# A change to a kernel

A Trainium2 kernel in raw Bass. Each change is traced through the code before it is run; then its result is given, and at the end why.

## The inputs

From the reference program:

~~~python
kernel_name = 'mk_prb_d4_jaxref_r8_4963f0'
~~~

The reference program's inputs, by name, type and shape:

~~~text
L0_attn_hidden_states: float32 [2, 2048, 128]
L0_attn_in_proj_w: float32 [128, 512]
L0_attn_conv_w: float32 [256, 4]
L0_attn_conv_b: float32 [256]
L0_attn_x_proj_w: float32 [256, 96]
L0_attn_dt_proj_w: float32 [64, 256]
L0_attn_dt_proj_b: float32 [256]
L0_attn_dt_ln_w: float32 [64]
L0_attn_b_ln_w: float32 [16]
L0_attn_c_ln_w: float32 [16]
L0_attn_A_log: float32 [256, 16]
L0_attn_D_skip: float32 [256]
L0_attn_out_proj_w: float32 [256, 128]
L0_attn_input_ln_w: float32 [128]
L0_attn_pre_moe_ln_w: float32 [128]
L0_attn_gate_w: float32 [128, 512]
L0_attn_up_w: float32 [128, 512]
L0_attn_down_w: float32 [512, 128]
L0_ffn_gate_w: float32 [32, 128]
L0_ffn_expert_gate: float32 [32, 64, 128]
L0_ffn_expert_up: float32 [32, 64, 128]
L0_ffn_expert_down: float32 [32, 128, 64]
L0_ffn_shared_gate_w: float32 [64, 128]
L0_ffn_shared_up_w: float32 [64, 128]
L0_ffn_shared_down_w: float32 [128, 64]
L1_attn_attention_mask: int32 [4, 512]
L1_attn_Wk: float32 [128, 128]
L1_attn_bk: float32 [128]
L1_attn_Wka: float32 [128, 128]
L1_attn_bka: float32 [128]
L1_attn_Wv: float32 [128, 128]
L1_attn_bv: float32 [128]
L1_attn_gamma: float32 [128]
L1_attn_beta: float32 [128]
L1_ffn_router_w: float32 [128, 4]
L1_ffn_router_b: float32 [4]
L1_ffn_load_balancer: float32 [4]
L1_ffn_sw_w1: float32 [128, 512]
L1_ffn_sw_w3: float32 [128, 512]
L1_ffn_sw_w2: float32 [512, 128]
L1_ffn_me_eq_w: float32 [128, 128]
L1_ffn_me_eq_b: float32 [128]
L1_ffn_me_wv: float32 [128, 128]
L1_ffn_me_bv: float32 [128]
L1_ffn_me_wo: float32 [128, 128]
L1_ffn_me_bo: float32 [128]
L1_ffn_me_c1w: float32 [128, 256]
L1_ffn_me_c1b: float32 [256]
L1_ffn_me_c2w: float32 [256, 128]
L1_ffn_me_c2b: float32 [128]
L1_ffn_ce_syn_w: float32 [128, 128]
L1_ffn_ce_syn_b: float32 [128]
L1_ffn_ce_wv: float32 [128, 128]
L1_ffn_ce_bv: float32 [128]
L1_ffn_ce_wo: float32 [128, 128]
L1_ffn_ce_bo: float32 [128]
L1_ffn_ce_n1g: float32 [128]
L1_ffn_ce_n1b: float32 [128]
L1_ffn_ce_f1w: float32 [128, 256]
L1_ffn_ce_f1b: float32 [256]
L1_ffn_ce_f2w: float32 [256, 128]
L1_ffn_ce_f2b: float32 [128]
L1_ffn_ce_n2g: float32 [128]
L1_ffn_ce_n2b: float32 [128]
L1_ffn_ce_gen_w: float32 [128, 128]
L1_ffn_ce_gen_b: float32 [128]
L1_ffn_ml_w1: float32 [128, 512]
L1_ffn_ml_b1: float32 [512]
L1_ffn_ml_w2: float32 [512, 128]
L1_ffn_ml_b2: float32 [128]
L2_attn_qkv_w: float32 [384, 128]
L2_attn_proj_w: float32 [128, 128]
L2_attn_proj_b: float32 [128]
L2_attn_curvature: float32 [1, 4, 1, 1]
L2_ffn_weight: float32 [128, 128]
L3_attn_Wq: float32 [128, 128]
L3_attn_bq: float32 [128]
L3_attn_Wk: float32 [128, 128]
L3_attn_bk: float32 [128]
L3_attn_Wv: float32 [128, 128]
L3_attn_bv: float32 [128]
L3_attn_Wo: float32 [128, 128]
L3_attn_bo: float32 [128]
L3_ffn_Wq: float32 [128, 512]
L3_ffn_Wkv: float32 [128, 1024]
L3_ffn_Ws: float32 [128, 8]
L3_ffn_Wo: float32 [8, 64, 128]
L3_ffn_bo: float32 [8, 128]
~~~

## The kernel

This version passes the check below. Parts that the changes do not touch are left out, as marked.

~~~python
from contextlib import ExitStack, contextmanager
import numpy as np
import concourse.bass as bass
from concourse import mybir
F32 = mybir.dt.float32
BF16 = mybir.dt.bfloat16
ALU = mybir.AluOpType
ACT = mybir.ActivationFunctionType
AX = mybir.AxisListType
B, S, D = 2, 2048, 128
T = B * S
CH = 512
NC = T // CH
CPB = S // CH
# ... lines 15 to 19 left out
        self.at, n = {}, 0
# ... lines 21 to 56 left out
class Scope:
# ... lines 58 to 70 left out
    def sb(self, name, shape, dt=F32):
        return self.stack.enter_context(self.nc.sbuf_tensor(f"{self.name}_{name}", shape, dt))
    def ps(self, name, shape, dt=F32):
        return self.stack.enter_context(self.nc.psum_tensor(f"{self.name}_{name}", shape, dt))
    def sem(self, name):
        self.sems.append(self.nc.alloc_semaphore(f"{self.name}_{name}"))
        return self.sems[-1]
def wait(eng, sem, value, alone=None):
    eng.wait_ge(sem, value)
    if alone is not None:
        eng.sem_inc(alone, 1)
class Steps:
    def __init__(self, eng, sem):
        self.eng, self.sem, self.base, self.k = eng, sem, 0, 0
# ... lines 85 to 90 left out
        base = self.base + self.k
# ... lines 92 to 95 left out
        self.base, self.k = base + n * per, 0
def load(nc, name, pairs):
    with Scope(nc, name) as sc:
        loaded = sc.sem("loaded")
        with nc.Block() as block:
            @block.sync
            def _(sp):
                for dst, src in pairs:
                    sp.dma_start(dst, src).then_inc(loaded, 16)
                sp.wait_ge(loaded, 16 * len(pairs))
# ... lines 106 to 111 left out
        ps = sc.ps("ps", [128, NC * CH])
# ... lines 113 to 115 left out
        act_waits, dve_waits = sc.sem("act_waits"), sc.sem("dve_waits")
# ... lines 117 to 119 left out
            def _(pe):
                if center:
                    with pe.Fori(0, NC) as c:
                        pe.matmul(cols(ps[0:mean_w.shape[1], :], c), mean_w, cols(src, c), start=True, stop=True).then_inc(mean_ready, 1)
                with pe.Fori(0, NC) as c:
                    wait(pe, squared, c + 1)
                    pe.matmul(cols(ps[0:mean_w.shape[1], :], c), mean_w, cols(sq, c), start=True, stop=True).then_inc(var_ready, 1)
# ... lines 127 to 157 left out
        ps = sc.ps("ps", [128, NC * CH])
        ready, act_done, dve_done = sc.sem("ready"), sc.sem("act_done"), sc.sem("dve_done")
        counts = {"act": 0, "dve": 0}
        before = []
# ... lines 162 to 167 left out
        def place(job, b, k):
            pad = job.get("pad", 0)
            return job["dst"][:, bass.ds(b * (S + pad) + k * CH + pad, CH)]
# ... lines 171 to 213 left out
def expert_blocks(nc, name, src, blocks, weights, dst, resid, bias=None):
# ... lines 215 to 219 left out
        w_ps, o_ps = sc.ps("w_ps", [128, 2, CH]), sc.ps("o_ps", [128, CH])
        g_sb, h_sb = sc.sb("g_sb", [128, 2, CH]), sc.sb("h_sb", [128, 2, CH])
        gate_ready, factors_ready = sc.sem("gate_ready"), sc.sem("factors_ready")
        act_done, hid_done, own = sc.sem("act_done"), sc.sem("hid_done"), sc.sem("dve_step")
        down_done, out_free, pe_waits = sc.sem("down_done"), sc.sem("out_free"), sc.sem("pe_waits")
# ... lines 225 to 278 left out
    pad, RING = K_CONV - 1, 8
    with Scope(nc, "inconv") as sc:
        ps = sc.ps("ps", [128, RING, CH])
        made, copied, conv_step, conv_done, silu_done = (sc.sem(n) for n in ("made", "copied", "conv_step", "conv_done", "silu_done"))
        def place(c, shift):
            return slice((c // CPB) * (S + pad) + (c % CPB) * CH + shift, (c // CPB) * (S + pad) + (c % CPB) * CH + shift + CH)
# ... lines 285 to 331 left out
        own, added = sc.sem("dve_step"), sc.sem("added")
# ... lines 333 to 435 left out
        g_ps, u_ps, w_ps, o_ps = (sc.ps(n, [128, CH]) for n in ("g_ps", "u_ps", "w_ps", "o_ps"))
# ... lines 437 to 442 left out
        pool_waits, dve_waits, act_waits = (sc.sem(n) for n in ("pool_waits", "dve_waits", "act_waits"))
# ... lines 444 to 523 left out
                def emit(g):
                    for n in range(NE):
                        decays(g, n)
                        if known(g, n, 1):
                            sigmoid(*at(g, n, 1))
# ... lines 529 to 536 left out
                def weigh(g, n):
                    lasting(c_copied, blk(g, n) + 2)
                    for k in range(2):
                        lasting(scanned, u(g, n, k) + 3)
                        lasting(hc_used, u(g, n, k) + 1)
                        pool.tensor_tensor(hC[:, k, :], h[:, k, :], c_sb[:, :], ALU.mult).then_inc(hc_ready, 1)
# ... lines 543 to 545 left out
                def emit(g):
                    for n in range(NE):
                        weigh(g, n)
                        if known(g, n, 1):
                            silu(*at(g, n, 1))
# ... lines 551 to 574 left out
                def keep(g, n, k):
                    wait(dve, scanned, u(g, n, k) + 3)
                    dve.tensor_copy(carry[:, n + k * D_STATE:n + k * D_STATE + 1], h[:, k, CH - 1:CH]).then_inc(carried, 1)
# ... lines 578 to 640 left out
def build(nc, io):
    Scope.ended = []
    with ExitStack() as top:
        def keep(name, shape, dt=F32):
            return top.enter_context(nc.sbuf_tensor(name, shape, dt))
# ... lines 646 to 693 left out
        mm = pe.matmul(ps[:, t * n:(t + 1) * n], src[:, t * 128:(t + 1) * 128], w, start=True, stop=True)
    return mm
def top_mask(dve, steps, score, sel, k, e, tri, gt, eq, rank):
    other = score.unsqueeze(2).to_broadcast([128, NT, e, e])
# ... lines 698 to 709 left out
        ps = sc.ps("ps", [128, T], BF16)
        own, parts_done, turned, copied = sc.sem("dve_step"), sc.sem("parts_done"), sc.sem("turned"), sc.sem("copied")
# ... lines 712 to 726 left out
            def _(pe):
                pe.wait_ge(parts_done, 1)
                for q in range(NT // per):
                    for t in range(q * per, (q + 1) * per):
                        mm = pe.transpose(ps[0:3 * e, t * 128:(t + 1) * 128], parts[:, t, :], ident_b)
                    mm.then_inc(turned, 1)
# ... lines 733 to 735 left out
        score, work = sc.sb("score", [128, NT, NE0]), sc.sb("work", [128, NT, NE0])
# ... lines 737 to 739 left out
        ps = sc.ps("ps", [128, NT * NE0])
        own, logits_ready, scored = sc.sem("dve_step"), sc.sem("logits_ready"), sc.sem("scored")
        maxed = sc.sem("maxed")
        with nc.Block() as block:
            @block.tensor
            def _(pe):
                router_logits(pe, ps, src, router, NE0).then_inc(logits_ready, 1)
            @block.scalar
            def _(act):
                act.wait_ge(logits_ready, 1)
                act.activation(score[:, :, :].rearrange("p t e -> p (t e)"), ps[:, :], ACT.Sigmoid).then_inc(scored, 1)
# ... lines 751 to 775 left out
        at = p.at["router"][0]
# ... lines 777 to 783 left out
        own, weighted, act_steps = sc.sem("dve_step"), sc.sem("weighted"), sc.sem("act_step")
# ... lines 785 to 816 left out
        top, total = sc.sb("top", [128, NT, 1]), sc.sb("total", [128, NT, 1])
        ps, b_ps = sc.ps("ps", [128, NT * NE1]), sc.ps("b_ps", [128, len(biases), NE1])
        b_sb = sc.sb("b_sb", [128, len(biases), NE1])
        biases_ready = sc.sem("biases_ready")
        own, logits_ready, shifted, exped = sc.sem("dve_step"), sc.sem("logits_ready"), sc.sem("shifted"), sc.sem("exped")
        with nc.Block() as block:
            @block.tensor
            def _(pe):
                for k, b in enumerate(biases):
                    mm = pe.matmul(b_ps[:, k, :], ones_row, b, start=True, stop=True)
                mm.then_inc(biases_ready, 1)
                router_logits(pe, ps, src, router, NE1).then_inc(logits_ready, 1)
            @block.scalar
            def _(act):
                act.wait_ge(shifted, 1)
                act.activation(ex[:, :, :], rank[:, :, :], ACT.Exp).then_inc(exped, 1)
# ... lines 833 to 854 left out
        w_ps, o_ps = sc.ps("w_ps", [128, 2, n, CH]), sc.ps("o_ps", [128, 2, CH])
        o_sb = sc.sb("o_sb", [128, 2, CH])
        spread, out_ready, out_copied = sc.sem("spread"), sc.sem("out_ready"), sc.sem("out_copied")
        own, done = sc.sem("dve_step"), sc.sem("done")
# ... lines 859 to 870 left out
            def _(act):
                for c in range(NC):
                    act.wait_ge(out_ready, c + 1)
                    if c >= 2:
                        act.wait_ge(done, c - 1)
                    act.activation(o_sb[:, c % 2, :], o_ps[:, c % 2, :], ACT.Identity, bias=bias).then_inc(out_copied, 1)
# ... lines 877 to 899 left out
        ps = sc.ps("ps", [128, 8, CH])
# ... lines 901 to 945 left out
HEADS, HD = 16, 8
N_DOT, N_HYP = 6, 4
ST = S // 128
# ... lines 949 to 952 left out
        ps = sc.ps("ps", [128, NT * n])
        made, copied = sc.sem("made"), sc.sem("copied")
        with nc.Block() as block:
            @block.tensor
            def _(pe):
                for t in range(NT):
                    mm = pe.matmul(ps[:, t * n:(t + 1) * n], src[:, t * 128:(t + 1) * 128], w, start=True, stop=True)
                    if t % per == per - 1:
                        mm.then_inc(made, 1)
            @block.scalar
            def _(act):
                for q in range(NT // per):
                    act.wait_ge(made, q + 1)
                    act.activation(dst[:, q * per:(q + 1) * per, :],
                                   ps[:, q * CH:(q + 1) * CH].rearrange("p (t n) -> p t n", n=n), ACT.Copy).then_inc(copied, 1)
# ... lines 968 to 977 left out
        turned, sq = sc.sb("turned", [128, 2, CH]), sc.sb("sq", [128, 2, CH])
# ... lines 979 to 990 left out
                def project(n):
                    j, c = steps_of[n]
                    if n >= 2:
                        pe.wait_ge(rotated, n - 1)
                    pe.matmul(a_ps[:, n % 2, :], jobs[j]["w"], cols(xn, c), start=True, stop=True)
                    pe.matmul(t_ps[:, n % 2, :], jobs[j]["ws"], cols(xn, c), start=True, stop=True).then_inc(projected, 1)
# ... lines 997 to 1093 left out
        turned_sb = sc.sb("turned", [128, 3, 2, 128], BF16)
        ps = sc.ps("ps", [128, 3, 2, 128], BF16)
        own, split, turned, copied, stored = (sc.sem(k) for k in ("dve_step", "split", "turned_", "copied", "stored"))
# ... lines 1097 to 1111 left out
            def _(pe):
                pe.wait_ge(split, 1)
                for q in range(3):
                    for k, (o, w) in enumerate(pieces):
                        mm = pe.transpose(ps[0:w, q, k, :], parts[:, q, o:o + w], ident_b)
                    mm.then_inc(turned, 1)
            @block.sync
            def _(sp):
                sp.wait_ge(copied, len(pieces))
                for q in range(3):
                    for k, (o, w) in enumerate(pieces):
                        sp.dma_start(dram[q, o:o + w, :], turned_sb[0:w, q, k, :]).then_inc(stored, 16)
                sp.wait_ge(stored, 48 * len(pieces))
Q_STACK, K_STACK = (0, 0, 0, 1, 1, 2), (0, 1, 2, 0, 1, 0)
NP = len(Q_STACK)
def load_stacks(sp, q_dst, k_dst, qd, kd, head, b, sem, rows=HD, at=0):
# ... lines 1128 to 1133 left out
def causal_pass(nc, name, loads, rows, pairs, head0, values, o_dram, z_dram, mask_b, ident_b, chain=None):
    nh = 2 * len(STEPS)
    SP_RING, P_RING = 3, 4
# ... lines 1137 to 1139 left out
        P = sc.sb("P", [128, P_RING, 2, CH])
        o_sb = sc.sb("o_sb", [128, S])
        s_ps, o_ps = sc.ps("s_ps", [128, SP_RING, 2, CH]), sc.ps("o_ps", [128, CH])
        loaded, v_ready = [sc.sem(f"loaded{hp}") for hp in range(pairs)], sc.sem("v_ready")
        scored, exped, summed = sc.sem("scored"), sc.sem("exped"), sc.sem("summed")
        o_copied, o_stored, pool_step = sc.sem("o_copied"), sc.sem("o_stored"), sc.sem("pool_step")
        alone, sp_waits = sc.sem("pool_waits"), sc.sem("sp_waits")
# ... lines 1147 to 1240 left out
def paired_pass(nc, name, loads, rows, pairs, head0, values, o_dram, z_dram, mask_b, ident_b, ext):
    nh = 2 * len(STEPS)
    SP_RING, P_RING, M_RING, PER_N = 2, 4, 3, 2
# ... lines 1244 to 1252 left out
        P = sc.sb("P", [128, P_RING, 2, CH])
        o_sb = sc.sb("o_sb", [128, 2, S])
        mu = sc.sb("mu", [128, 2, ST, CPB])
        s_ps, m_ps, o_ps = sc.ps("s_ps", [128, SP_RING, 2, CH]), sc.ps("m_ps", [128, M_RING, CH]), sc.ps("o_ps", [128, CH])
        loaded, m_loaded = [sc.sem("loaded0"), sc.sem("loaded1")], [sc.sem("m_loaded0"), sc.sem("m_loaded1")]
        v_ready, filled, cleared = sc.sem("v_ready"), sc.sem("filled"), sc.sem("cleared")
        scored, exped, summed = sc.sem("scored"), sc.sem("exped"), sc.sem("summed")
        m_scored, reduced, kept = sc.sem("m_scored"), sc.sem("reduced"), sc.sem("kept")
        o_copied, o_stored = sc.sem("o_copied"), [sc.sem("o_stored0"), sc.sem("o_stored1")]
        n_dma, m_dma = [0], [0]
        def half(c, n=64):
            return slice(64 * c, 64 * c + n)
# ... lines 1265 to 1521 left out
                def shift(n):
                    qc, _, lo = STEPS[n // 2]
                    half = n % 2
                    dve.wait_ge(logged, hp * nh + (n + 1))
                    dve.tensor_tensor(u[:, n % 4, :, lo:], u[:, n % 4, :, lo:], mb[:, qc, 2 * half:2 * half + 2, lo:],
                                      ALU.subtract).then_inc(shifted, 1)
# ... lines 1528 to 1567 left out
                def score(hp, n):
                    lo = STEPS[n // 2][2]
                    at = u[:, n % 4, :, lo:]
                    act.wait_ge(scaled, hp * nh + (n + 1))
                    steps(act.activation(at, at, ACT.Ln))
                    act.activation(at, at, ACT.Exp, scale=-1.0).then_inc(logged, 1)
# ... lines 1574 to 1591 left out
NH3, DH3, TOP3 = 8, 64, 3
def column_softmax_sums(nc, qd, kd, r_dram, xn, side_weights, side_dram):
    NHD, G, RING, E_RING, LAG = B * 16, 8, 3, 12, 11
    HALF = S // 2
    rows = NP * HD
    FIRST, LOOP = 2, 6
    N_LOOP = (NHD - FIRST) // LOOP
    with Scope(nc, "cs") as sc:
        q, k = sc.sb("q", [128, 2, S], BF16), sc.sb("k", [128, 2, S], BF16)
        E = sc.sb("E", [128, E_RING, 2, HALF])
        neg, z = sc.sb("neg", [128, 2, G, 2]), sc.sb("z", [128, 2, G, 2])
# ... lines 1603 to 1606 left out
        s_ps, r_ps, side_ps = sc.ps("s_ps", [128, RING, HALF]), sc.ps("r_ps", [128, CH]), sc.ps("side_ps", [128, CH])
# ... lines 1608 to 1610 left out
        SIDE_AT = {at + n: (kind, ((0,), (1,), (2, 3))[n]) for kind, at in enumerate((3, 7, 11)) for n in range(3)}
        loaded, r_stored = [sc.sem("loaded0"), sc.sem("loaded1")], [sc.sem("r_stored0"), sc.sem("r_stored1")]
        scored, maxed, exped = sc.sem("scored"), sc.sem("maxed"), sc.sem("exped")
        gap_ready, gap_exped, w_ready = sc.sem("gap_ready"), sc.sem("gap_exped"), sc.sem("w_ready")
        summed, r_copied, own, cleared = sc.sem("summed"), sc.sem("r_copied"), sc.sem("pool_step"), sc.sem("cleared")
# ... lines 1616 to 1618 left out
        class Segment:
# ... lines 1620 to 1627 left out
            def slot(self, t, ring, per_tile=1):
# ... lines 1629 to 1633 left out
        with nc.Block() as block:
            @block.sync
            def _(sp):
                def get(it, p):
                    head = it * 2 + p
# ... lines 1639 to 1672 left out
            def _(pe):
                def score(seg, t, h):
# ... lines 1675 to 1678 left out
                    for c in range(2):
                        half = slice(64 * c, 64 * c + 64)
# ... lines 1681 to 1695 left out
                def side(seg, e, kind, quarters):
# ... lines 1697 to 1702 left out
                    for j in quarters:
                        part = slice(j * 128, (j + 1) * 128)
# ... lines 1705 to 1708 left out
                def emit(seg):
# ... lines 1710 to 1717 left out
                last = Segment(N_LOOP - 1, LOOP)
# ... lines 1719 to 1721 left out
            def _(act):
                def emit(seg):
                    for t in seg.tiles():
# ... lines 1725 to 1732 left out
                        if t % ST in SIDE_AT and SIDE_AT[t % ST][1][-1] == 3:
                            kind, e = SIDE_AT[t % ST][0], t // ST
# ... lines 1735 to 1743 left out
            def _(pool):
# ... lines 1745 to 1754 left out
                def join(seg, n):
# ... lines 1756 to 1769 left out
                def emit(seg):
# ... lines 1771 to 1780 left out
            def _(dve):
# ... lines 1782 to 1796 left out
                def emit(seg):
                    for t in seg.tiles():
                        for h in range(2):
                            u, j, g = 2 * t + h, t % G, (t // G) % 2
                            dve.wait_ge(scored, seg.count(2 * ST, u + 1))
                            dve.tensor_reduce(neg[:, g, j, h:h + 1], s_ps[:, seg.slot(u, RING, 2), :], AX.X, ALU.max,
                                              negate=True).then_inc(maxed, 1)
# ... lines 1804 to 1813 left out
                last = Segment(N_LOOP - 1, LOOP)
                invert(last, LOOP * ST // G - 1)
                collect(last, LOOP - 1)
def embed_attention(nc, x, xn, C, W, io, qf, kf, vf):
    with Scope(nc, "l3a") as sc:
        qd = nc.dram_tensor("q3_parts", (3, 128, T), BF16).ap()
        kd = nc.dram_tensor("k3_parts", (3, 128, T), BF16).ap()
        r_dram = nc.dram_tensor("r3", (NT, S), F32).ap()
# ... lines 1822 to 1833 left out
        spread = r_dram.rearrange("e (c t) -> c e t", c=16)
# ... lines 1835 to 1838 left out
def route_top3(nc, src, router, tri, s):
    with Scope(nc, "route3") as sc:
        sel, rank = sc.sb("sel", [128, NT, NH3]), sc.sb("rank", [128, NT, NH3])
        gt, eq = (sc.sb(n, [128, NT, NH3, NH3]) for n in ("gt", "eq"))
        ps = sc.ps("ps", [128, NT * NH3])
        own, logits_ready, scored = sc.sem("dve_step"), sc.sem("logits_ready"), sc.sem("scored")
        with nc.Block() as block:
            @block.tensor
            def _(pe):
                router_logits(pe, ps, src, router, NH3).then_inc(logits_ready, 1)
            @block.scalar
            def _(act):
                act.wait_ge(logits_ready, 1)
                act.activation(s.rearrange("p t e -> p (t e)"), ps[:, :], ACT.Sigmoid).then_inc(scored, 1)
            @block.vector
            def _(dve):
                steps = Steps(dve, own)
                dve.wait_ge(scored, 1)
                top_mask(dve, steps, s, sel[:, :, :], TOP3, NH3, tri, gt[:, :, :, :], eq[:, :, :, :], rank[:, :, :])
                steps(dve.tensor_tensor(s, s, sel[:, :, :], ALU.mult))
def start_output(nc, x, s, bo, ident, acc):
    with Scope(nc, "start") as sc:
        sT = sc.sb("sT", [NH3, 2, 4, 128])
        s_ps, a_ps = sc.ps("s_ps", [128, 2, CH]), sc.ps("a_ps", [128, 2, 4, 128])
        turned, turned_sb, added = sc.sem("turned"), sc.sem("turned_sb"), sc.sem("added")
        copied = [sc.sem("copied0"), sc.sem("copied1")]
        with nc.Block() as block:
            @block.tensor
            def _(pe):
                def turn(q):
                    if q >= 2:
                        pe.wait_ge(turned_sb, q - 1)
                    for t in range(4):
                        mm = pe.transpose(s_ps[0:NH3, q % 2, t * 128:(t + 1) * 128], s[:, 4 * q + t, :], ident)
                    mm.then_inc(turned, 1)
                turn(0)
                for q in range(NT // 4):
                    if q + 1 < NT // 4:
                        turn(q + 1)
                    if q >= 2:
                        pe.wait_ge(copied[q % 2], q // 2)
                    pe.wait_ge(turned_sb, q + 1)
                    for t in range(4):
                        tile = 4 * q + t
                        pe.matmul(a_ps[:, q % 2, t, :], x[:, tile * 128:(tile + 1) * 128], ident, start=True, stop=False)
                        mm = pe.matmul(a_ps[:, q % 2, t, :], sT[:, q % 2, t, :], bo, start=False, stop=True)
                    mm.then_inc(added, 1)
            @block.vector
            def _(dve):
                for q in range(NT // 4):
                    dve.wait_ge(turned, q + 1)
                    if q >= 2:
                        dve.wait_ge(added, q - 1)
                    dve.tensor_copy(sT[:, q % 2, :, :].rearrange("p t n -> p (t n)"), s_ps[0:NH3, q % 2, :]).then_inc(turned_sb, 1)
            @block.scalar
            def _(act):
                for q in range(NT // 4):
# ... lines 1896 to 1944 stand in the diff
                def get(it, p):
                    at = bass.ds(it * DH3, DH3)
                    for c in range(2):
                        for dst, src in ((q, qd), (k, kd)):
                            sp.dma_start(dst[half(c), p, :], src[at, p * S:(p + 1) * S]).then_inc(loaded[p], 16)
                    sp.dma_start(v[:, p, :, :].rearrange("p t d -> p (t d)"),
                                 vd[bass.ds(it, 1), :, p * ST * DH3:(p + 1) * ST * DH3].rearrange("h p n -> (h p) n")).then_inc(loaded[p], 16)
                get(0, 0)
                get(0, 1)
                with sp.Fori(0, NH3 - 1) as it:
                    for p in range(2):
                        wait(sp, weighed, it * N + (p + 1) * (N // 2), sp_waits)
# ... lines 1957 to 2068 stand in the diff
                        if u == 1:
                            if not (first and quad == 0):
                                wait(pool, zs_ready, it * QUADS + quad, pool_waits)
                            pool.tensor_tensor(psum[:, :, :], P[:, (g - 1) % RING, :, :], P[:, g % RING, :, :], ALU.add).then_inc(pooled, 2)
                        else:
                            wait(pool, pooled, it * N + g, pool_waits)
                            pool.tensor_tensor(psum[:, :, :], psum[:, :, :], P[:, g % RING, :, :], ALU.add).then_inc(pooled, 1)
                        if u == UNITS - 1:
                            if not (first and quad < 2):
                                pool.wait_ge(z_ready, it * QUADS + (quad - 1))
                            wait(pool, pooled, it * N + (g + 1), pool_waits)
                            pool.tensor_tensor(zs[:, quad % 2, :], psum[:, 0, :], psum[:, 1, :], ALU.add).then_inc(zs_ready, 1)
                heads(pool, emit)
# ... lines 2082 to 2152 stand in the diff
        parts = sc.sb("parts", [128, 2, 3, T], BF16)
        rest = sc.sb("rest", [128, 4, CH])
        ps = sc.ps("ps", [128, 4, CH])
        made, high, rested, mid, low = (sc.sem(n) for n in ("made", "high", "rested", "mid", "low"))
        stored = [sc.sem("stored0"), sc.sem("stored1")]
        steps = [(j, c) for j in range(len(jobs)) for c in range(NC)]
        with nc.Block() as block:
            @block.tensor
            def _(pe):
                for n, (j, c) in enumerate(steps):
                    if n >= 4:
                        pe.wait_ge(rested, n - 3)
                    pe.matmul(ps[:, n % 4, :], jobs[j][0], cols(xn, c), start=True, stop=True).then_inc(made, 1)
            @block.scalar
            def _(act):
                def middle(n):
                    j, c = steps[n]
                    act.wait_ge(rested, n + 1)
                    act.activation(parts[:, j % 2, 1, c * CH:(c + 1) * CH], rest[:, n % 4, :], ACT.Copy).then_inc(mid, 1)
                for n, (j, c) in enumerate(steps):
                    if c == 0 and j >= 2:
                        act.wait_ge(stored[j % 2], n_stores * (j // 2))
                    act.wait_ge(made, n + 1)
                    act.activation(parts[:, j % 2, 0, c * CH:(c + 1) * CH], ps[:, n % 4, :],
                                   ACT.Copy if jobs[j][2] is None else ACT.Identity, scale=jobs[j][1],
                                   **({} if jobs[j][2] is None else dict(bias=jobs[j][2]))).then_inc(high, 1)
# ... lines 2179 to 2182 left out
            def _(dve):
                def last(n):
                    j, c = steps[n]
                    dve.wait_ge(mid, n + 1)
                    at = slice(c * CH, (c + 1) * CH)
                    dve.tensor_tensor(parts[:, j % 2, 2, at], rest[:, n % 4, :], parts[:, j % 2, 1, at], ALU.subtract).then_inc(low, 1)
                for n, (j, c) in enumerate(steps):
# ... lines 2190 to 2196 left out
                    if n >= 2:
                        last(n - 2)
# ... lines 2199 to 2220 left out
            def _(sp):
                for dst, src in pairs:
                    sp.dma_start(dst, src).then_inc(stored, 16)
                sp.wait_ge(stored, 16 * len(pairs))
# ... lines 2225 to 2229 left out
            def _(dve):
                for n, other in enumerate(others):
                    if n:
                        dve.wait_ge(added, n)
                    dve.tensor_tensor(dst[:, :], dst[:, :], other, ALU.add).then_inc(added, 1)
def mamba(nc, x, xn, C, io, wT):
    pm, pf = PACKS["m"], PACKS["f"]
    with Scope(nc, "mamba") as sc:
        pad = K_CONV - 1
        xs, zs = sc.sb("xs", [128, 2, T]), sc.sb("zs", [128, 2, T])
# ... lines 2240 to 2276 left out
def layouts(i):
# ... lines 2278 to 2313 left out
    head = np.arange(128) // HD
# ... lines 2315 to 2329 left out
    l3 = dict(a3, FWq=i["L3_ffn_Wq"], FWk=i["L3_ffn_Wkv"][:, :512], FWv=i["L3_ffn_Wkv"][:, 512:], Ws=i["L3_ffn_Ws"],
              wo2=np.concatenate([wo, wo], axis=1).transpose(1, 0, 2), bo3=i["L3_ffn_bo"])
# ... lines 2332 to 2354 left out
    for row, block, columns in ones:
# ... lines 2356 to 2369 left out
~~~

## The check

Each version is built for the chip and then run in the instruction-level simulator with its race detector on. The run must end, and the outputs must be finite and agree with the reference within bounds. A version can fail by a data race, a semaphore race, a deadlock, NaN or inf, wrong values, a read of memory that it has not written, or a refusal by the build. The simulator fills memory that was never written with NaN and refuses most reads of bytes that still belong to an earlier tile.

## Change 1, to the kernel above

~~~diff
--- before.py
+++ after.py
@@ -1896,49 +1896,51 @@
                     act.wait_ge(added, q + 1)
                     act.activation(acc[:, 4 * q:4 * q + 4, :], a_ps[:, q % 2, :, :], ACT.Copy).then_inc(copied[q % 2], 1)
 def dense_attention(nc, qd, kd, vd, s, wo2, ident, acc):
-    QUADS, UNITS, AHEAD, NEXT, RING, SLOTS = 2 * CPB, 8, 12, 2, 8, 3
-    N = QUADS * UNITS
+    QUADS, UNITS, AHEAD, NEXT, RING, SLOTS = 2 * CPB, 8, 12, 2, 16, 2
+    N, PER_MAX = QUADS * UNITS, UNITS - 2
     with Scope(nc, "da") as sc:
         q, k = sc.sb("q", [128, 2, S]), sc.sb("k", [128, 2, S])
         v = sc.sb("v", [128, 2, ST, DH3])
         P = sc.sb("P", [128, RING, 2, CH])
-        mx, neg = sc.sb("mx", [128, 2, 4, 2]), sc.sb("neg", [128, 2, 4])
-        lift = sc.sb("lift", [128, 2, CH])
+        run, top = sc.sb("run", [128, 2, 2, CH]), sc.sb("top", [128, 2, CH])
+        neg = sc.sb("neg", [128, 2, 4])
         ones_f = sc.sb("ones_f", [128, 2])
         psum, zs = sc.sb("psum", [128, 2, CH]), sc.sb("zs", [128, 2, CH])
         rz, w = sc.sb("rz", [128, 4]), sc.sb("w", [128, 2, 4])
         o_sb = sc.sb("o_sb", [128, 2, CH])
-        s_ps = sc.ps("s_ps", [128, SLOTS, 2, CH])
+        s_ps, lift = sc.ps("s_ps", [128, SLOTS, 2, CH]), sc.ps("lift", [128, 2, CH])
         o_ps, x_ps = sc.ps("o_ps", [128, CH]), sc.ps("x_ps", [128, CH])
         loaded, cleared = [sc.sem("loaded0"), sc.sem("loaded1")], sc.sem("cleared")
-        neg_ready, spread, lifted = sc.sem("neg_ready"), sc.sem("spread"), sc.sem("lifted")
-        scored, taken, exped, weighed, pooled = sc.sem("scored"), sc.sem("taken"), sc.sem("exped"), sc.sem("weighed"), sc.sem("pooled")
+        scored, copied, maxed, joined = sc.sem("scored"), sc.sem("copied"), sc.sem("maxed"), sc.sem("joined")
+        turned, neg_ready, spread, shifted = sc.sem("turned"), sc.sem("neg_ready"), sc.sem("spread"), sc.sem("shifted")
+        exped, weighed, pooled = sc.sem("exped"), sc.sem("weighed"), sc.sem("pooled")
         zs_ready, z_ready, z_read = sc.sem("zs_ready"), sc.sem("z_ready"), sc.sem("z_read")
         o_copied, y_ready, y_added = sc.sem("o_copied"), sc.sem("y_ready"), sc.sem("y_added")
         own, alone, sp_waits, pool_waits = sc.sem("dve_step"), sc.sem("dve_waits"), sc.sem("sp_waits"), sc.sem("pool_waits")
+        act_waits, pe_waits = sc.sem("act_waits"), sc.sem("pe_waits")
         N_DMA = 5
         def half(c):
             return slice(64 * c, 64 * c + 64)
-        def units(last):
-            every = [[("max", g + AHEAD), ("exp", g + NEXT), ("exp", g + NEXT + 1), ("max", g + AHEAD + 1)] for g in range(0, N, 2)]
-            return [[u for u in step if u[1] < N or not last] for step in every]
-        START = [("max", g) for g in range(AHEAD)] + [("exp", g) for g in range(NEXT)]
-        PER = sum(len(step) for step in units(False))
-        def made_by(it, last, unit):
-            place = {u: n for n, u in enumerate(u for step in units(last) for u in step)}
-            if unit in place:
-                return it * PER + (len(START) + place[unit] + 1)
-            if isinstance(it, int) and it == 0:
-                return START.index(unit) + 1
-            early = sum(units(False), []).index((unit[0], unit[1] + N))
-            return it * PER + (len(START) + early - PER + 1)
+        def reach(eng, sem, value, alone=None):
+            if not isinstance(value, int) or value > 0:
+                wait(eng, sem, value, alone)
+        def unit(it, g):
+            return it * N + g
+        def place(g):
+            return g % N // (N // 2), g % N // UNITS, g % UNITS
+        def quad_of(it, g):
+            return it * QUADS + g // UNITS
+        def maxima_before(it, g):
+            return quad_of(it, g) * PER_MAX + max(g % UNITS - 1, 0)
         def heads(eng, emit):
-            emit(0, True, False)
+            emit(0, range(-AHEAD, N, 2), N * NH3)
             with eng.Fori(1, NH3 - 1) as it:
-                emit(it, False, False)
-            emit(NH3 - 1, False, True)
-        def before(it, quad):
-            return (it, quad - 1) if quad else (it - 1, QUADS - 1)
+                emit(it, range(0, N, 2), N * NH3)
+            emit(NH3 - 1, range(0, N, 2), N)
+        def scored_in(g, limit):
+            return [x for x in (g + AHEAD, g + AHEAD + 1) if x < limit]
+        def exped_in(g, limit):
+            return [x for x in (g + NEXT, g + NEXT + 1) if 0 <= x < limit]
         with nc.Block() as block:
             @block.sync
             def _(sp):
@@ -1957,112 +1959,107 @@
                         get(it + 1, p)
             @block.tensor
             def _(pe):
-                def scores(it, n, kind, g, slot):
-                    it, g = (it, g) if g < N else (it + 1, g - N)
-                    p, quad = g // (N // 2), g // UNITS
-                    if kind == "max" and g % (N // 2) == 0:
-                        pe.wait_ge(loaded[p], (it + 1) * (16 * N_DMA))
-                    if not (isinstance(n, int) and n < SLOTS):
-                        pe.wait_ge(taken, n - (SLOTS - 1))
+                def score(it, g):
+                    p, quad, u = place(g)
+                    if g % (N // 2) == 0:
+                        pe.wait_ge(loaded[p], (it + g // N + 1) * (16 * N_DMA))
+                    reach(pe, copied, unit(it, g - SLOTS + 1))
+                    reach(pe, maxed, maxima_before(it, g - SLOTS))
                     for c in range(2):
-                        if kind == "max":
-                            tile, part = (quad % CPB) * 4 + g % UNITS // 2, 2 * (g % 2) + c
-                            mm = pe.matmul(s_ps[:, slot, c, :], q[half(c), p, tile * 128:(tile + 1) * 128],
-                                           k[half(c), p, part * CH:(part + 1) * CH], start=True, stop=True)
-                        else:
-                            kt = 2 * (g % UNITS) + c
-                            mm = pe.matmul(s_ps[:, slot, c, :], k[half(c), p, kt * 128:(kt + 1) * 128],
-                                           q[half(c), p, (quad % CPB) * CH:(quad % CPB + 1) * CH], start=True, stop=True)
+                        kt = 2 * u + c
+                        mm = pe.matmul(s_ps[:, g % SLOTS, c, :], k[half(c), p, kt * 128:(kt + 1) * 128],
+                                       q[half(c), p, (quad % CPB) * CH:(quad % CPB + 1) * CH], start=True, stop=True)
                     mm.then_inc(scored, 1)
                 def weigh(it, g):
-                    p, quad, u = g // (N // 2), g // UNITS, g % UNITS
-                    pe.wait_ge(exped, it * N + (g + 1))
-                    if u == 0 and not (isinstance(it, int) and it * QUADS + quad == 0):
-                        pe.wait_ge(o_copied, it * QUADS + quad)
+                    p, quad, u = place(g)
+                    pe.wait_ge(exped, unit(it, g + 1))
+                    if u == 0:
+                        reach(pe, o_copied, quad_of(it, g))
                     for c in range(2):
                         mm = pe.matmul(o_ps[half(c), :], v[:, p, 2 * u + c, :], P[:, g % RING, c, :], start=(u == 0), stop=(u == UNITS - 1))
                     mm.then_inc(weighed, 1)
-                def spread_maxima(it, quad):
-                    pe.wait_ge(neg_ready, it * QUADS + (quad + 1))
-                    if not (isinstance(it, int) and it * QUADS + quad < 2):
-                        pe.wait_ge(y_added, it * QUADS + (quad - 1))
+                def turn(it, g):
+                    n = quad_of(it, g)
+                    pe.wait_ge(joined, n + 1)
+                    reach(pe, shifted, (n - 1) * UNITS)
                     for t in range(4):
-                        mm = pe.transpose(x_ps[:, t * 128:(t + 1) * 128], neg[:, quad % 2, t:t + 1].to_broadcast([128, 128]), ident)
+                        at = slice(t * 128, (t + 1) * 128)
+                        mm = pe.transpose(lift[:, g // UNITS % 2, at], top[:, g // UNITS % 2, at], ident)
+                    mm.then_inc(turned, 1)
+                def spread_maxima(it, g):
+                    pe.wait_ge(neg_ready, quad_of(it, g) + 1)
+                    for t in range(4):
+                        mm = pe.transpose(lift[:, g // UNITS % 2, t * 128:(t + 1) * 128],
+                                          neg[:, g // UNITS % 2, t:t + 1].to_broadcast([128, 128]), ident)
                     mm.then_inc(spread, 1)
-                def z_sums(it, quad, last=False):
-                    if last:
-                        pe.wait_ge(y_added, it * QUADS + quad)
-                    else:
-                        pe.wait_ge(lifted, it * QUADS + (quad + 2))
-                    pe.wait_ge(zs_ready, it * QUADS + (quad + 1))
+                def z_sums(it, g):
+                    n = quad_of(it, g)
+                    reach(pe, y_added, n)
+                    pe.wait_ge(zs_ready, n + 1)
                     for t in range(4):
-                        mm = pe.matmul(x_ps[:, 2 * t:2 * t + 2], zs[:, quad % 2, t * 128:(t + 1) * 128], ones_f[:, :], start=True, stop=True)
+                        mm = pe.matmul(x_ps[:, 2 * t:2 * t + 2], zs[:, g // UNITS % 2, t * 128:(t + 1) * 128], ones_f[:, :], start=True, stop=True)
                     mm.then_inc(z_ready, 1)
-                def project(it, quad):
-                    pe.wait_ge(z_read, it * QUADS + (quad + 1))
-                    pe.wait_ge(o_copied, it * QUADS + (quad + 1))
+                def project(it, g):
+                    n = quad_of(it, g)
+                    pe.wait_ge(z_read, n + 1)
+                    pe.wait_ge(o_copied, n + 1)
                     for t in range(4):
-                        mm = pe.matmul(x_ps[:, t * 128:(t + 1) * 128], o_sb[:, quad % 2, t * 128:(t + 1) * 128],
-                                       wo2[:, bass.ds(it * 128, 128)], start=True, stop=True)
+                        mm = pe.matmul(x_ps[:, t * 128:(t + 1) * 128], o_sb[:, g // UNITS % 2, t * 128:(t + 1) * 128],
+                                       wo2[:, bass.ds((it + g // N) * 128, 128)], start=True, stop=True)
                     mm.then_inc(y_ready, 1)
-                def emit(it, first, last):
-                    if first:
-                        pe.wait_ge(cleared, 1)
-                        for n, (kind, g) in enumerate(START):
-                            if (kind, g) == ("exp", 0):
-                                spread_maxima(it, 0)
-                            scores(it, n, kind, g, n % SLOTS)
-                    n = 0
-                    for g, step in zip(range(0, N, 2), units(last)):
-                        quad, u = g // UNITS, g % UNITS
-                        lag = not (first and quad == 0)
-                        for kind, unit in step:
-                            late = 1 if n < 2 else 0
-                            scores(it, it * PER + (len(START) + n + late), kind, unit, n % SLOTS)
-                            n += 1
-                        weigh(it, g)
-                        weigh(it, g + 1)
-                        if u == 0 and lag:
-                            z_sums(*before(it, quad))
-                        if u == 2 and lag:
-                            project(*before(it, quad))
-                        if u == 4 and not (last and quad == QUADS - 1):
-                            spread_maxima(*((it, quad + 1) if quad + 1 < QUADS else (it + 1, 0)))
-                    if last:
-                        z_sums(it, QUADS - 1, True)
-                        project(it, QUADS - 1)
+                def emit(it, steps, limit):
+                    for g in steps:
+                        u = g % UNITS
+                        first = isinstance(it, int) and it == 0
+                        if u == 4 and g - 2 + AHEAD < limit:
+                            turn(it, g - 4 + UNITS)
+                        for x in scored_in(g, limit):
+                            score(it, x)
+                        if g >= 0:
+                            weigh(it, g)
+                            weigh(it, g + 1)
+                        if u == 0 and (g > 0 or not first and g == 0):
+                            z_sums(it, g - UNITS)
+                        if u == 2 and (g > 2 or not first and g == 2):
+                            project(it, g - 2 - UNITS)
+                        if u == 4 and g - 2 + AHEAD < limit:
+                            spread_maxima(it, g - 4 + UNITS)
+                pe.wait_ge(cleared, 1)
                 heads(pe, emit)
+                z_sums(NH3 - 1, N - UNITS)
+                project(NH3 - 1, N - UNITS)
             @block.scalar
             def _(act):
-                def exp(it, last, g):
-                    act.wait_ge(taken, made_by(it, last, ("exp", g)))
+                def keep(it, g):
+                    act.wait_ge(scored, unit(it, g + 1))
+                    reach(act, weighed, unit(it, g - RING + 1))
+                    reach(act, pooled, unit(it, g - RING + 1))
+                    act.activation(P[:, g % RING, :, :], s_ps[:, g % SLOTS, :, :], ACT.Copy).then_inc(copied, 1)
+                def exp(it, g):
+                    act.wait_ge(shifted, unit(it, g + 1))
                     act.activation(P[:, g % RING, :, :], P[:, g % RING, :, :], ACT.Exp).then_inc(exped, 1)
-                def copy_lift(it, quad):
-                    act.wait_ge(spread, it * QUADS + (quad + 1))
-                    act.activation(lift[:, quad % 2, :], x_ps[:, :], ACT.Copy).then_inc(lifted, 1)
-                def copy_o(it, quad):
-                    act.wait_ge(weighed, it * N + (quad + 1) * UNITS)
-                    if not (isinstance(it, int) and it * QUADS + quad < 2):
-                        act.wait_ge(y_ready, it * QUADS + (quad - 1))
-                    act.activation(o_sb[:, quad % 2, :], o_ps[:, :], ACT.Copy).then_inc(o_copied, 1)
-                def emit(it, first, last):
-                    if first:
-                        copy_lift(it, 0)
+                def copy_o(it, g):
+                    n = quad_of(it, g)
+                    act.wait_ge(weighed, unit(it, g + UNITS))
+                    reach(act, y_ready, n - 1)
+                    act.activation(o_sb[:, g // UNITS % 2, :], o_ps[:, :], ACT.Copy).then_inc(o_copied, 1)
+                def emit(it, steps, limit):
+                    for g in steps:
+                        first = isinstance(it, int) and it == 0
+                        for x in scored_in(g, limit):
+                            keep(it, x)
+                        if g % UNITS == 0 and (g > 0 or not first and g == 0):
+                            copy_o(it, g - UNITS)
+                        for x in exped_in(g, limit):
+                            exp(it, x)
+                heads(act, emit)
+                copy_o(NH3 - 1, N - UNITS)
+            @block.gpsimd
+            def _(pool):
+                def emit(it, steps, limit):
                     for g in range(N):
                         quad, u = g // UNITS, g % UNITS
-                        exp(it, last, g)
-                        if u == 1 and not (first and quad == 0):
-                            copy_o(*before(it, quad))
-                        if u == 7 and not (last and quad == QUADS - 1):
-                            copy_lift(*((it, quad + 1) if quad + 1 < QUADS else (it + 1, 0)))
-                    if last:
-                        copy_o(it, QUADS - 1)
-                heads(act, emit)
-            @block.gpsimd
-            def _(pool):
-                def emit(it, first, last):
-                    for g in range(N):
-                        quad, u = g // UNITS, g % UNITS
+                        first = isinstance(it, int) and it == 0
                         if u == 0:
                             continue
                         pool.wait_ge(exped, it * N + (g + 1))
@@ -2082,71 +2079,78 @@
             @block.vector
             def _(dve):
                 dve.memset(ones_f[:, :], 1.0).then_inc(cleared, 1)
-                steps = Steps(dve, own)
-                PER_QUAD = 1
-                def maxima(it, g, made, slot):
-                    dve.wait_ge(scored, made)
-                    dve.tensor_reduce(mx[:, g // UNITS % 2, g % UNITS // 2, g % 2:g % 2 + 1], s_ps[:, slot, :, :].rearrange("p c n -> p (c n)"),
-                                      AX.X, ALU.max, negate=True).then_inc(taken, 1)
-                def join(it, quad, made):
-                    wait(dve, taken, made, alone)
-                    if not (isinstance(it, int) and it * QUADS + quad < 2):
-                        dve.wait_ge(spread, it * QUADS + (quad - 1))
-                    dve.tensor_reduce(neg[:, quad % 2, :], mx[:, quad % 2, :, :], AX.X, ALU.min).then_inc(neg_ready, 1)
-                def shift(it, g, made, slot):
-                    quad = g // UNITS
-                    dve.wait_ge(scored, made)
+                steps_done = Steps(dve, own)
+                def maxima(it, g):
+                    u = g % UNITS
+                    if u < 2:
+                        return
+                    dve.wait_ge(scored, unit(it, g + 1))
+                    if u < 4:
+                        wait(dve, copied, unit(it, g - 1))
+                        other = P[:, (g - 2) % RING, :, :]
+                    else:
+                        wait(dve, maxed, quad_of(it, g) * PER_MAX + (u - 3))
+                        other = run[:, u % 2, :, :]
+                    dve.tensor_tensor(run[:, u % 2, :, :], s_ps[:, g % SLOTS, :, :], other, ALU.max).then_inc(maxed, 1)
+                def join(it, g):
+                    n = quad_of(it, g)
+                    wait(dve, maxed, n * PER_MAX + PER_MAX)
+                    steps_done(dve.tensor_tensor(run[:, 0, :, :], run[:, 0, :, :], run[:, 1, :, :], ALU.max))
+                    reach(dve, turned, n - 1)
+                    dve.tensor_tensor(top[:, g // UNITS % 2, :], run[:, 0, 0, :], run[:, 0, 1, :], ALU.max).then_inc(joined, 1)
+                def negate(it, g):
+                    n = quad_of(it, g)
+                    dve.wait_ge(turned, n + 1)
+                    reach(dve, spread, n - 1)
+                    dve.tensor_reduce(neg[:, g // UNITS % 2, :], lift[:, g // UNITS % 2, :].rearrange("p (t k) -> p t k", t=4),
+                                      AX.X, ALU.max, negate=True).then_inc(neg_ready, 1)
+                def shift(it, g):
                     if g % UNITS == 0:
-                        dve.wait_ge(lifted, it * QUADS + (quad + 1))
-                    if not (isinstance(it, int) and it * N + g < RING):
-                        dve.wait_ge(weighed, it * N + (g - RING + 1))
-                        dve.wait_ge(pooled, it * N + (g - RING + 1))
-                    dve.tensor_tensor(P[:, g % RING, :, :], s_ps[:, slot, :, :], lift[:, quad % 2, :].unsqueeze(1).to_broadcast([128, 2, CH]),
-                                      ALU.add).then_inc(taken, 1)
-                def weights(it, quad):
-                    dve.wait_ge(z_ready, it * QUADS + (quad + 1))
+                        dve.wait_ge(spread, quad_of(it, g) + 1)
+                    at = P[:, g % RING, :, :]
+                    dve.wait_ge(copied, unit(it, g + 1))
+                    dve.tensor_tensor(at, at, lift[:, g // UNITS % 2, :].unsqueeze(1).to_broadcast([128, 2, CH]), ALU.add).then_inc(shifted, 1)
+                def weights(it, g):
+                    n, quad = quad_of(it, g), g // UNITS % QUADS
+                    head = it + g // N
+                    dve.wait_ge(z_ready, n + 1)
                     dve.reciprocal(rz[:, :], x_ps[:, 0:8:2]).then_inc(z_read, 1)
-                    wait(dve, z_read, it * QUADS + (quad + 1), alone)
-                    p, first_tile = quad // CPB, (quad // CPB) * ST + (quad % CPB) * 4
-                    steps(dve.tensor_tensor(w[:, quad % 2, :].unsqueeze(2), rz[:, :].unsqueeze(2),
-                                            s[:, first_tile:first_tile + 4, bass.ds(it, 1)], ALU.mult))
-                def add(it, quad):
-                    dve.wait_ge(y_ready, it * QUADS + (quad + 1))
+                    wait(dve, z_read, n + 1, alone)
+                    tile = (quad // CPB) * ST + (quad % CPB) * 4
+                    steps_done(dve.tensor_tensor(w[:, quad % 2, :].unsqueeze(2), rz[:, :].unsqueeze(2),
+                                                 s[:, tile:tile + 4, bass.ds(head, 1)], ALU.mult))
+                def add(it, g):
+                    quad = g // UNITS % QUADS
+                    dve.wait_ge(y_ready, quad_of(it, g) + 1)
                     first_tile = (quad // CPB) * ST + (quad % CPB) * 4
                     for t in range(4):
                         tile = acc[:, first_tile + t, :]
                         ins = dve.scalar_tensor_tensor(out=tile, in0=x_ps[:, t * 128:(t + 1) * 128], scalar=w[:, quad % 2, t:t + 1], in1=tile,
                                                        op0=ALU.mult, op1=ALU.add)
                     ins.then_inc(y_added, 1)
-                def take(it, kind, g, made, slot):
-                    it, g = (it, g) if g < N else (it + 1, g - N)
-                    if kind == "max":
-                        maxima(it, g, made, slot)
-                        if g % UNITS == UNITS - 1:
-                            join(it, g // UNITS, made)
-                    else:
-                        shift(it, g, made, slot)
-                def emit(it, first, last):
-                    if first:
-                        for n, (kind, g) in enumerate(START):
-                            take(it, kind, g, n + 1, n % SLOTS)
-                    n = 0
-                    for g, step in zip(range(0, N, 2), units(last)):
-                        quad, u = g // UNITS, g % UNITS
-                        if u == 2 and not (first and quad == 0):
-                            weights(*before(it, quad))
-                        if u == 4 and not (first and quad == 0):
-                            add(*before(it, quad))
-                        for kind, unit in step:
-                            take(it, kind, unit, it * PER + (len(START) + n + 1), n % SLOTS)
-                            n += 1
-                    if last:
-                        weights(it, QUADS - 1)
-                        add(it, QUADS - 1)
-                def counted(it, first, last):
-                    steps.base, steps.k = (0, 0) if first else (it * (PER_QUAD * QUADS) - 1, 0)
-                    emit(it, first, last)
-                heads(dve, counted)
+                PER_HEAD = 2 * QUADS
+                def emit(it, steps, limit):
+                    first = isinstance(it, int) and it == 0
+                    if not first:
+                        steps_done.base, steps_done.k = it * PER_HEAD, 0
+                    for g in steps:
+                        u = g % UNITS
+                        lag = g >= UNITS or not first
+                        for x in scored_in(g, limit):
+                            maxima(it, x)
+                        if u == 2 and g + AHEAD < limit:
+                            join(it, g + AHEAD - 6)
+                        if u == 2 and g > 0 and lag:
+                            weights(it, g - 2 - UNITS)
+                        if u == 4 and g - 2 + AHEAD < limit:
+                            negate(it, g - 4 + UNITS)
+                        if u == 4 and g > 0 and lag:
+                            add(it, g - 4 - UNITS)
+                        for x in exped_in(g, limit):
+                            shift(it, x)
+                heads(dve, emit)
+                weights(NH3 - 1, N - UNITS)
+                add(NH3 - 1, N - UNITS)
 def project_parts(nc, name, xn, jobs):
     n_stores = 16 * len(jobs[0][3])
     with Scope(nc, name) as sc:
~~~

### Trace

1. The hunks in order.
   - Constants: RING 8→16, SLOTS 3→2, and PER_MAX=6. With QUADS=8 and UNITS=8, N=64.
   - Buffers: `mx` and SBUF `lift` go; `run` [128,2,2,512] and `top` [128,2,512] come. `lift` becomes PSUM.
   - Semaphores: `taken` and `lifted` go; `copied`, `maxed`, `joined`, `turned`, `shifted`, `act_waits`, `pe_waits` come.
   - Helpers: `reach`, `unit`, `place`, `quad_of`, `maxima_before`. `heads` now passes step ranges, and the first head starts at -12.
   - PE: `score` computes each tile once; `turn` is new; `spread_maxima` writes `lift`; `z_sums` and `project` take g.
   - ACT: `keep` copies scores to P, then `exp`, then `copy_o`.
   - Pool: only the signature of `emit` changes and `first` is derived from `it`.
   - DVE: `maxima`, `join`, `negate`, `shift`, `weights` and `add` are rewritten, with PER_HEAD=16.

2. Space in PSUM. `s_ps` takes 2·2·2 KiB, which is 4 banks; `lift` takes 2, `o_ps` 1 and `x_ps` 1. The sum is 8 banks, exactly the 8 that the Trainium skill's PSUM page gives. In SBUF, P grows from 32 to 64 KiB and the net growth is about 40 KiB. The listed tensors of this scope come to about 128 KiB, but the outer tensors are in omitted lines, so no full total can be formed.

3. Operand rules. `run` is `tensor_tensor(s_ps, P or run)`, one PSUM input and one SBUF input. `shift` takes P from SBUF and `lift` from PSUM. The skill's limit is one PSUM tensor input on VectorE, and both keep it. The transposes are fp32 to fp32. ACT writes P in SBUF. All are legal.

4. Ring of score slots, middle trip. For `score(0, 10)`: `reach(pe, copied, 9)` covers the ACT read of unit 8. `maxima_before(0, 8)` is 1·6+0=6, and unit 8 has u=0, which `maxima` skips. For g=12 the value is `maxima_before(0,10)`=6+1=7, the maximum of unit 10. Slot reuse is therefore covered for both readers.

   ACT and DVE both read the same `s_ps` slot. For u≥4, `maxima` waits on `scored` and `maxed`, while `keep` of that unit waits on `scored`, `weighed` and `pooled`. Two engines can thus read one bank and quadrant together, which the skill's PSUM page reports as a collision even for read with read. Does a line separate them? For unit 4, `maxima` waits for `scored` 5 and `maxed` 2, and `keep(4)` waits for `scored` 5. Nothing printed orders the pair. Whether the simulator reports two reads is not stated, so this stays a lesser risk.

5. P ring. `keep(0, 16)` needs `weighed`≥1 and `pooled`≥1, and DVE's read `P[(g-2)%RING]` in `maxima` of unit 2 or 3 precedes `shift` of those units on the DVE queue. `shift` completes before `exp`, which completes before `weigh`. The chain closes reuse.

6. Start of head 0, where the range is negative. `heads` calls `emit(0, range(-AHEAD, N, 2), N * NH3)`, so g = -12, -10, -8, -6, -4, -2, 0 and so on. Python gives -12 % 8 = 4, -10 % 8 = 6, -8 % 8 = 0, -6 % 8 = 2, -4 % 8 = 4.

   `join` runs at u=2: g=-6 gives `join(0, -6+12-6)`, quad 0. That is the intended first join. `turn` runs at u=4: g=-4 gives `turn(0, 0)`, quad 0, as intended. But g=-12 also has u=4. Does the guard stop it? The guard is `if u == 4 and g - 2 + AHEAD < limit`: -12-2+12 = -2, and -2 < 512 holds. It bounds only the upper end.

7. Effect on PE at g=-12. `turn(0, -8)` has n = -8//8 = -1. `pe.wait_ge(joined, 0)` is met at once, and `reach(pe, shifted, -16)` is skipped. The slot is (-8//8) % 2 = 1, so PE transposes all of `top[:, 1, :]` into `lift[:, 1, :]`. The only writer of `top[:, 1, :]` is `join` for an odd quad, first for quad 1 at g=2. No memset exists in this scope for `top`; the only one is on `ones_f`. This read has no earlier write under that name.

8. Effect on DVE at g=-12. `maxima(0, 0)` and `maxima(0, 1)` return because u<2. Then `if u == 4 and g - 2 + AHEAD < limit: negate(it, g - 4 + UNITS)` runs as `negate(0, -8)`: `dve.wait_ge(turned, 0)` passes, and `reach(dve, spread, -2)` is skipped. It reads `lift[:, 1, :]` directly after the memset, while PE still has to see `cleared`. Nothing has filled `lift` by then, and it writes `neg[:, 1, :]`.

9. The same pair is also unordered. PE's transpose waits only for `cleared`, and the DVE reduce only for `turned`≥0. They touch one bank with nothing between them. PE's `spread_maxima(0, -8)` waits for `neg_ready`≥0 and reads `neg[:, 1, :]`, again unordered with the DVE write.

10. Later counts. The stray trip leaves `turned`, `neg_ready` and `spread` one too high. At g=-4, `negate(0, 0)` waits `turned`≥1, already met by the stray increment, so it may read `lift[:, 0, :]` before the real `turn(0, 0)`. `shift(0, 0)` waits `spread`≥1, also already met. The fault does not heal after the start.

11. Remaining guards. `z_sums`, `project`, `weights` and `add` all demand g>0 in head 0, and `copy_o` likewise; `weigh` demands g≥0, and `exped_in` filters x≥0. Only `turn`, `spread_maxima` and `negate` lack a lower bound. In the last head, limit 64 stops them at g=60 (70<64 is false), after g=52 (62<64) handled quad 7. That end closes. For `steps_done`, each head makes 8 joins and 8 weights. Head 0 makes joins for quads 0–7, plus quad 0 of head 1 at g=58 (58+12-6=64), and 7 weights: 9+7=16=PER_HEAD. The reset is right.

12. Weighing. The stray trip at g=-12 is certain on every schedule. The first bytes touched wrongly are `lift[:, 1, :]` by DVE and `top[:, 1, :]` by PE, neither written before in this scope. The same trip holds an unordered PE/DVE pair on `lift`, a race which is the close alternative, depending on which check reports first. The ACT/DVE read pair of step 4 ranks below both. The forecast is a failure at the unwritten read, with the race as runner-up.

Verdict before the run: it reads memory that it has not written, or goes out of bounds (chance of passing: 3 in 100).

### Result

The version failed with a data race.

~~~text
PsumBankConflict: PSUM bank conflict (core 0): PE WRITE(da_lift) and the earlier DVE READ(da_lift) both use PSUM bank 5, partitions 0-31, and nothing orders them: the earlier instruction is DVE instruction #5073 and engine PE is only synchronized with DVE instructions through #5072.
Prior Instruction I-33795 : DVE TensorReduce wait:S[da_turned]>=0 out=[dt.float32@da_neg_set+4:[[8, 128], [1, 4]]] in=[dt.float32@da_lift_set+512:[[1024, 128], [128, 4], [1, 128]]] op=AluOpType.max axis=AxisListType.X negate=True  update:S[da_neg_ready]++1
Current Instruction I-29251 :  PE Matmult wait:S[da_joined]>=0 out=[dt.float32@da_lift_set+512:[[1024, 128], [1, 128]]] in=[dt.float32@consts_set+352:[[565, 128], [1, 128]], dt.float32@da_top_set+512:[[1024, 128], [1, 128]]] start_tensor_calc=True stop_tensor_calc=True is_transpose=True tile_size=(128, 128) tile_position=(0, 0) 
~~~

## Trying a fix

Steps 6 to 9 found it: DVE #5073 (`da_turned`>=0) and PE's `da_lift` write in bank 5 (`da_joined`>=0) belong to the g=-12 trip. All three guards need the lower bound 4 - UNITS. Step 4's unordered `s_ps` readers need a `copied` wait in `maxima`.

~~~diff
--- before.py
+++ after.py
@@ -2012,5 +2012,5 @@
                         u = g % UNITS
                         first = isinstance(it, int) and it == 0
-                        if u == 4 and g - 2 + AHEAD < limit:
+                        if u == 4 and g >= 4 - UNITS and g - 2 + AHEAD < limit:
                             turn(it, g - 4 + UNITS)
                         for x in scored_in(g, limit):
@@ -2023,5 +2023,5 @@
                         if u == 2 and (g > 2 or not first and g == 2):
                             project(it, g - 2 - UNITS)
-                        if u == 4 and g - 2 + AHEAD < limit:
+                        if u == 4 and g >= 4 - UNITS and g - 2 + AHEAD < limit:
                             spread_maxima(it, g - 4 + UNITS)
                 pe.wait_ge(cleared, 1)
@@ -2086,4 +2086,5 @@
                         return
                     dve.wait_ge(scored, unit(it, g + 1))
+                    dve.wait_ge(copied, unit(it, g + 1))
                     if u < 4:
                         wait(dve, copied, unit(it, g - 1))
@@ -2143,5 +2144,5 @@
                         if u == 2 and g > 0 and lag:
                             weights(it, g - 2 - UNITS)
-                        if u == 4 and g - 2 + AHEAD < limit:
+                        if u == 4 and g >= 4 - UNITS and g - 2 + AHEAD < limit:
                             negate(it, g - 4 + UNITS)
                         if u == 4 and g > 0 and lag:
~~~

The first `turn`, `negate` and `spread_maxima` now run at g=-4 for quad 0, so their counts start at 1 and match every wait. The added wait puts ACT's read of a score slot before DVE's. It closes no cycle: `keep` of unit g+13 needs only units through g-3 weighed and pooled. Left-out lines, the SBUF total and a same-engine hazard hidden by the early stop remain as risks, though the printed counts agree. Chance of passing: 80 in 100.

The patched version passed the check.

The run confirms that this patch clears the reported conflict; it was not run on a chip. The three bounds cure the fault and give up nothing wanted. The added `copied` wait ends the overlap of ACT's and DVE's reads of one slot, and holds `maxima` behind the P ring. Alternatively, `keep` could wait on `maxed` for units with u≥2.

## Why change 1 failed

The deciding rule is in the message and on the skill page on PSUM: two engines on one bank and quadrant need an order. Before the change a separate `START` list under `if first:` made the first scores, so no guard met a negative g. The kernel could also fail on a chip: it does not arbitrate the bank, overlapping accesses raise `PSUM_COLLISION`, and the surplus counts permit wrong maxima (not run).

The trace in hindsight. Steps 6 to 10 found the cause and step 9 the reported pair; step 12 ranked it wrongly. It assumed that the check for unwritten reads would report first. Raw Bass scopes reuse memory: other scopes allocate `ps` as `[128, NC * CH]`, 16 KiB per partition, all eight banks. `lift` therefore likely held old written data, but the simulator refuses most reads of bytes that still belong to an earlier tile too. Step 8's "Nothing has filled `lift` by then" is not certain: once `cleared` is set, nothing keeps PE's transpose from coming before the DVE read. The run got past that DVE read and named the PE write. Empty waits, by contrast, leave the pair unordered on every schedule.

Step 4 confined the ACT/DVE pair to u≥4, but `maxima` reads `s_ps` from u=2, and its `copied` wait covers units only through g-2. Step 4's "`maxed` 2" for unit 4 is false: the wait is for 0·6+(4-3)=1, which leaves the pair just as unordered. The skill page on PSUM counts read with read as a collision, so by that rule this is a second fault on a chip (not run). Before the change DVE alone read `s_ps`. The patched version lacks the fault: `maxima` waits `copied` of its own unit.

Step 5 should name the `shift` of units 0 and 1, whose P slots `maxima` reads. Step 11's 8 joins and 8 weights per head are false for the last head, which makes 7 and 9, harmlessly. Its claim that only `turn`, `spread_maxima` and `negate` lack a lower bound is false too: the guard of `join` has none, but its only negative trip is the intended g = -6.

To carry over. When a prologue is folded into a loop with a negative start, evaluate each `%` guard at the first trips and check that no wait which must order something there has a value of zero or less. Where memory is touched by two engines through such empty waits, weigh the unordered pair beside an unwritten read: the pair is unordered on every schedule, and either check may report first.
